# A change to a kernel

A Trainium2 kernel in Tile for eight cores. Each change is traced through the code before it is run; then its result is given, and at the end why.

## The inputs

From the reference program:

~~~python
kernel_name = 'mk_flamingo_gated_d1_seqx_r2_1efce2'
~~~

The reference program's inputs, by name, type and shape, before any split over the cores:

~~~text
x: bfloat16 [16, 100, 512]
ctx_1024: bfloat16 [16, 722, 512]
g_xattn: bfloat16 [1]
g_ffn: bfloat16 [1]
L0_xattn_w_sim: bfloat16 [1536]
L0_xattn_b_sim: bfloat16 [1]
L0_xattn_W_qv: bfloat16 [2048, 512]
L0_xattn_b_qv: bfloat16 [512]
L0_ffn_q_w: bfloat16 [512, 512]
L0_ffn_q_b: bfloat16 [512]
L0_ffn_k_w: bfloat16 [512, 256]
L0_ffn_k_b: bfloat16 [256]
L0_ffn_v_w: bfloat16 [512, 256]
L0_ffn_v_b: bfloat16 [256]
L0_ffn_o_w: bfloat16 [512, 512]
L0_ffn_o_b: bfloat16 [512]
L0_ffn_router_w: bfloat16 [512, 8]
L0_ffn_router_b: bfloat16 [8]
L0_ffn_w1: bfloat16 [8, 512, 1024]
L0_ffn_b1: bfloat16 [8, 1024]
L0_ffn_w2: bfloat16 [8, 1024, 512]
L0_ffn_b2: bfloat16 [8, 512]
~~~

## The kernel

This version passes the check below. Lines that stand in the diff are not repeated here, as marked.

~~~python
import concourse.bass as bass
import concourse.tile as tile
from concourse import mybir
from concourse.kernels.custom_comms.operand import get_peer_info
from concourse.libnrt import ArmIdentity
BF = mybir.dt.bfloat16
F32 = mybir.dt.float32
AF = mybir.ActivationFunctionType
ALU = mybir.AluOpType
AX = mybir.AxisListType
ET_ = mybir.EngineType
CORES = ("core_a", "core_b", "hbm")
# ... lines 13 to 19 stand in the diff
    nc = tc.nc
    out = outs[0]
    V, S, G, P = nc.vector, nc.scalar, nc.gpsimd, nc.tensor
    D = nc.sync.dma_start
    with tc.sbuf_pool(name="sb", bufs=1) as sb, tc.psum_pool(name="ps", bufs=1) as psp:
# ... lines 25 to 33 stand in the diff
        V.memset(ones[:], 1.0)
        ident = t("ident", [128, 128])
        identf = t("identf", [128, 128], F32)
        V.memset(ident[:], 0.0)
        V.memset(identf[:], 0.0)
        for idt in (ident, identf):
            G.affine_select(out=idt[:], in_=idt[:], compare_op=ALU.not_equal, fill=1.0, base=0,
# ... lines 41 to 47 stand in the diff
        for b in range(2):
            va = t(f"vaug{b}", [T, 16, 17])
            G.memset(va[:], 1.0)
            vaug.append(va)
        lom = t("lom", [128, 1], F32)
        pidx = t("pidx", [128, 1], mybir.dt.int32)
        G.iota(pidx[:], pattern=[[0, 1]], base=0, channel_multiplier=1)
        V.tensor_scalar(out=pidx[:], in0=pidx[:], scalar1=4, scalar2=1, op0=ALU.logical_shift_right, op1=ALU.bitwise_and)
        V.tensor_copy(out=lom[:], in_=pidx[:])
# ... lines 57 to 78 stand in the diff
        D(out=kwc[:], in_=ins["L0_ffn_k_w"].rearrange("(k p) n -> p k n", p=128))
        for u in range(2):
            D(out=line[0:1, QBO:QBO + 512].rearrange("o (h u c) -> o h u c", u=2, c=16)[:, :, u, :],
              in_=ins["L0_ffn_q_b"].rearrange("(o h c) -> o h c", o=1, c=32)[:, :, 0:16])
            D(out=line[0:1, KBO:KBO + 512].rearrange("o (h u c) -> o h u c", u=2, c=16)[:, :, u, :],
              in_=ins["L0_ffn_k_b"].rearrange("(o h c) -> o h c", o=1, c=16))
        vw = t("vw", [128, 4, 256])
        D(out=vw[:], in_=ins["L0_ffn_v_w"].rearrange("(k p) n -> p k n", p=128))
        D(out=line[0:1, VBO:VBO + 256], in_=row2(ins["L0_ffn_v_b"]))
        ow = t("ow", [128, 2, 512])
        D(out=ow[:], in_=ins["L0_ffn_o_w"][0:256, :].rearrange("(k p) n -> p k n", p=128))
        rw = t("rw", [128, 4, 8])
        D(out=rw[:], in_=ins["L0_ffn_router_w"].rearrange("(k p) n -> p k n", p=128))
        D(out=line[0:1, RBO:RBO + 8], in_=row2(ins["L0_ffn_router_b"]))
        rows2 = t("rows2", [68, 128])
        D(out=rows2[0:4, :], in_=ins["L0_ffn_o_b"].rearrange("(r c) -> r c", c=128))
        D(out=rows2[4:68, :], in_=ins["L0_ffn_b1"].rearrange("e (r c) -> (e r) c", c=128))
        b2_sb = t("b2_sb", [8, 512])
        D(out=b2_sb[:], in_=ins["L0_ffn_b2"][:, :])
        def load_expert(e, nm):
            w1 = sb.tile([128, 4, 1024], BF, name=f"w1_{nm}", tag="w1", bufs=5)
            D(out=w1[:], in_=ins["L0_ffn_w1"][e].rearrange("(k p) n -> p k n", p=128))
            w2 = sb.tile([128, 8, 512], BF, name=f"w2_{nm}", tag="w2", bufs=5)
            D(out=w2[:], in_=ins["L0_ffn_w2"][e].rearrange("(k p) n -> p k n", p=128))
            return w1, w2
        W2C, W3C = 4, 8
        OB, B1 = 0, 4
        cols = t("cols", [128, 12], F32)
        colsb = t("colsb", [128, 4])
        cols2 = t("cols2", [128, 68], F32)
        tg = t("tg", [128, 4], F32)
        def junk(n):
            for _ in range(n):
                pj = bank("junk", [128, 512])
                P.matmul(pj[:], lhsT=ones[:, 0:128], rhs=ones[:, 0:512], start=True, stop=True)
        def ln_stats(src, nm):
            st = t(f"st_{nm}", [T, 6], F32)
            mv = t(f"mv_{nm}", [T, 2], F32)
            V.bn_stats(out=st[:], in_=src)
            V.bn_aggr(out=mv[:], in_=st[:])
            rs = t(f"rs_{nm}", [T, 1], F32)
            V.tensor_scalar(out=rs[:], in0=mv[:, 1:2], scalar1=1e-5, scalar2=None, op0=ALU.add)
            G.tensor_tensor(out=rs[:], in0=rs[:], in1=mhalf[0:T, :], op=ALU.pow)
# ... lines 122 to 134 stand in the diff
        def enc_tr(b):
            pt = bank(f"encp{b}", [128, 4, T], BF)
            for k in range(4):
                P.transpose(pt[:, k, :], enc[b][:, k * 128:(k + 1) * 128], ident[0:T, 0:T])
            for k in range(4):
                if k < 2:
                    V.tensor_scalar(out=encS[b][:, k], in0=pt[:, k], scalar1=cols[:, W3C + k:W3C + k + 1],
                                    scalar2=cols[:, W2C + k:W2C + k + 1], op0=ALU.mult, op1=ALU.add)
                else:
# ... lines 144 to 149 stand in the diff
            for tt in (2 * q, 2 * q + 1):
                n = 128 if tt < 5 else 82
                o = (tt % 2) * 128
                for k in range(4):
# ... lines 154 to 168 stand in the diff
                n = 128 if tt < 5 else 82
                P.transpose(pe[0:n, tt, :], En[b][:, tt * 128:tt * 128 + n], ident[0:T, 0:T])
            V.tensor_copy(out=ET[b][:, 0:3, :], in_=pe[:, 0:3, :])
            S.copy(out=ET[b][:, 3:5, :], in_=pe[:, 3:5, :])
            S.copy(out=ET[b][0:82, 5, :], in_=pe[0:82, 5, :])
        def hq_mm(b):
            ph = bank(f"hqp{b}", [128, 4, T])
            for k in range(4):
# ... lines 177 to 189 stand in the diff
            pr = bank(f"rt{b}", [T, 1])
            for k in range(4):
                P.matmul(pr[:], lhsT=encT[b][:, k, :], rhs=colsb[:, k:k + 1], start=k == 0, stop=k == 3)
            V.tensor_scalar(out=m[b][:], in0=nm[b][:], scalar1=-1.0, scalar2=tg[0:T, 2:3], op0=ALU.mult, op1=ALU.add)
            V.tensor_tensor(out=r[b][:], in0=pr[:], in1=m[b][:], op=ALU.add)
            V.tensor_copy(out=rb[b][:], in_=r[b][:].to_broadcast([T, 128]))
        ecol = pair("ecol", [T, 1])
        def prow_mm(b):
            prow = bank(f"rrow{b}", [128, T])
            P.matmul(prow[:], lhsT=rb[b][:], rhs=identf[0:T, 0:T], start=True, stop=True)
            nR = t(f"nR{b}", [128, 1], F32)
            V.tensor_reduce(out=nR[:], in_=prow[:], axis=AX.X, op=ALU.max, negate=True)
            S.activation(out=ecol[b][:], in_=r[b][:], func=AF.Exp, bias=nR[0:T, :])
        def hc_mm(b):
            phc = bank(f"hcp{b}", [128, 5])
            for k in range(4):
                P.matmul(phc[:, k:k + 1], lhsT=enc[b][:, k * 128:(k + 1) * 128], rhs=ecol[b][:], start=True, stop=True)
            P.matmul(phc[:, 4:5], lhsT=ones[0:T, 0:128], rhs=ecol[b][:], start=True, stop=True)
            rS = t(f"rS{b}", [128, 1], F32)
# ... lines 209 to 237 stand in the diff
        QT, KT, mT = pair("QT", [128, 4, T]), pair("KT", [128, 4, T]), t("mT", [128, 4, 2, T])
        aoT = pair("aoT", [128, 2, T])
        nm16 = pair("nm16_", [T, 4, 4])
        psts, EA, aon = ([[None] * 4 for _ in range(2)] for _ in range(3))
        def dup():
            for u in range(2):
                if u:
                    G.tensor_copy(out=qd[:, :, :, 1, :], in_=qd[:, :, :, 0, :])
                G.tensor_copy(out=kd[:, :, :, u, :], in_=kwc[:].rearrange("p k (h c) -> p k h c", c=16))
        def hs_tr(b):
            pt = bank(f"hsp{b}", [128, 4, T], BF)
            for k in range(4):
                P.transpose(pt[:, k, :], hss[b][:, k * 128:(k + 1) * 128], ident[0:T, 0:T])
            S.copy(out=hsT[b][:, 0:2, :], in_=pt[:, 0:2, :])
            V.tensor_copy(out=hsT[b][:, 2:4, :], in_=pt[:, 2:4, :])
        def q_mm(b):
            pq = bank(f"pq{b}", [128, 4, T])
            for tt in range(4):
                P.matmul(pq[:, tt], lhsT=line[:, QBO + tt * 128:QBO + (tt + 1) * 128], rhs=ones[:, 0:T], start=True, stop=False)
                for k in range(4):
                    P.matmul(pq[:, tt], lhsT=qd[:, k, 4 * tt:4 * tt + 4].rearrange("p h u c -> p (h u c)"), rhs=hsT[b][:, k, :], start=False, stop=k == 3)
            qhi = t(f"qhi{b}", [128, 4, T])
            S.copy(out=qhi[:], in_=pq[:])
            V.scalar_tensor_tensor(out=QT[b][:], in0=qhi[:], scalar=lom[:], in1=pq[:], op0=ALU.mult, op1=ALU.add)
        def k_mm(b):
            pk = bank(f"pk{b}", [128, 4, T])
            for tt in range(4):
                P.matmul(pk[:, tt], lhsT=line[:, KBO + tt * 128:KBO + (tt + 1) * 128], rhs=ones[:, 0:T], start=True, stop=False)
                for k in range(4):
                    P.matmul(pk[:, tt], lhsT=kd[:, k, 4 * tt:4 * tt + 4].rearrange("p h u c -> p (h u c)"), rhs=hsT[b][:, k, :], start=False, stop=k == 3)
            S.copy(out=KT[b][:], in_=pk[:])
        def v_mm(b):
            pv = bank(f"pv{b}", [T, 256])
            P.matmul(pv[:], lhsT=ones[:, 0:T], rhs=line[:, VBO:VBO + 256], start=True, stop=False)
# ... lines 272 to 304 stand in the diff
                for tt in range(4):
                    h = 4 * tt + a
                    P.matmul(pao[:, h, :], lhsT=EA[b][a][:, tt, :], rhs=vaug[b][:, h, :], start=True, stop=True)
            rec = t(f"rec{b}", [T, 16], F32)
            V.reciprocal(out=rec[:], in_=pao[:, :, 16])
            aon[b] = t(f"aon{b}", [T, 256])
            V.tensor_tensor(out=aon[b][:].rearrange("p (h c) -> p h c", c=16), in0=pao[:, :, 0:16], in1=rec[:].unsqueeze(2).to_broadcast([T, 16, 16]), op=ALU.mult)
        def ao_tr(b):
            pa = bank(f"aoTp{b}", [128, 2, T], BF)
            for k in range(2):
                P.transpose(pa[:, k, :], aon[b][:, k * 128:(k + 1) * 128], ident[0:T, 0:T])
            V.tensor_copy(out=aoT[b][:], in_=pa[:])
        def pm_mm(b):
            for hf in range(2):
                pm = bank(f"pm{b}{hf}", [128, 2, T])
                for u in range(2):
                    tt = 2 * hf + u
                    for k in range(2):
                        P.matmul(pm[:, u], lhsT=ow[:, k, tt * 128:(tt + 1) * 128], rhs=aoT[b][:, k, :], start=k == 0, stop=k == 1)
                for u in range(2):
                    tt = 2 * hf + u
                    if hf == 0:
                        S.activation(out=mT[:, tt, b, :], in_=pm[:, u], func=AF.Identity, bias=cols2[:, OB + tt:OB + tt + 1])
                    else:
                        V.tensor_scalar(out=mT[:, tt, b, :], in0=pm[:, u], scalar1=cols2[:, OB + tt:OB + tt + 1], scalar2=None, op0=ALU.add)
        comb = pair("comb", [T, 8])
        cb = t("cb", [128, 8, 2, T])
        combT = pair("combT", [8, T])
        def router(b):
            pl = bank(f"pl{b}", [T, 8])
# ... lines 335 to 350 stand in the diff
        def cb_mm(b, e0):
            pcb = bank(f"pcb{b}{e0}", [128, 4, T])
            for u in range(4):
                P.matmul(pcb[:, u, :], lhsT=comb[b][:, e0 + u:e0 + u + 1].to_broadcast([T, 128]), rhs=ident[0:T, 0:T], start=True, stop=True)
            V.tensor_copy(out=cb[:, e0:e0 + 4, b, :], in_=pcb[:])
        def combt_mm(b):
            pct = bank(f"pct{b}", [8, T], BF)
            P.transpose(pct[:], comb[b][:], ident[0:T, 0:T])
            V.tensor_copy(out=combT[b][:], in_=pct[:])
# ... lines 360 to 366 stand in the diff
                acc_mm(b, dt_, b2_sb[:, dt_ * 128:(dt_ + 1) * 128], combT[b][:], False)
        pend = []
        def drain_one(last=()):
            w2, f, hw, bs = pend.pop(0)
            for b in bs:
                for dt_ in range(4):
                    acc_mm(b, dt_, w2[:, f, dt_ * 128:(dt_ + 1) * 128], hw[:, b - bs[0], :], b in last)
        def h1_mm(nm_, w1, e, f, bs):
            nb = len(bs)
            p1 = bank(f"h{nm_}_{f}", [128, nb, T])
# ... lines 377 to 383 stand in the diff
            hw = sb.tile([128, 2, T], BF, name=f"hw{nm_}_{f}", tag="hw", bufs=6)
            V.tensor_tensor(out=hw[:, 0:nb, :], in0=g1[:, 0:nb, :], in1=cb[:, e, bs[0]:bs[0] + nb, :], op=ALU.mult)
# ... lines 386 to 399 stand in the diff
            colp = bank("colp", [128, 12], BF)
# ... lines 401 to 428 stand in the diff
            v_mm(0)
# ... lines 430 to 511 stand in the diff
        rows_out = out.rearrange("(r b) t d -> t b r d", r=8)
        with tc.collective(replica_groups=[list(range(8))], shared_outs=[every[:]], sems=2) as cc:
            cc.wait_entry_barrier(synchronizes=[every[:]])
            for arm in tc.SwitchCoreId([ET_.Pool, ET_.SP], n=128):
                rk = arm.logical % 8
                dst = place[arm.logical - rk]
                if rk:
                    peer = get_peer_info(arm.pa, dst)
                    for b in range(2):
                        cc.remote_dma(every[:, b, rk, :], mine[b][:], remote_sem=cc.sems[b], pid=peer.peer_pid,
                                      routing_id=peer.peer_routing_id, dma_engine_mask=peer.peer_dma_mask)
                else:
                    n = sum(bin(get_peer_info(place[arm.logical + q], dst).peer_dma_mask).count("1") for q in range(1, 8))
                    for b in range(2):
                        D(out=rows_out[:, b, 0:1], in_=mine[b][:].unsqueeze(1))
                        cc.wait_inc(cc.sems[b], n, acquire=[every[:, b]], block_collective=True)
                        D(out=rows_out[:, b, 1:8], in_=every[:, b, 1:8, :])
~~~

## The check

Each version is built for the chip and then run in the instruction-level simulator with its race detector on. The run must end, and the outputs must be finite and agree with the reference within bounds. A version can fail by a data race, a semaphore race, a deadlock, NaN or inf, wrong values, a read of memory that it has not written, or a refusal by the build. The simulator fills memory that was never written with NaN and refuses most reads of bytes that still belong to an earlier tile. Tile gives a tile its slot at its first write; tiles of one tag take their slots in the order in which the code first writes them, while other ready work may be reordered; a deadlock over slots is found when the kernel is built.

## Change 1, to the kernel above

~~~diff
--- before.py
+++ after.py
@@ -13,7 +13,7 @@
 T = 100
 L = 722
 NE = 8
-SOLO = 3
+SOLO = 2
 def input_shard_spec():
     return {"x": (CORES, None, None), "ctx_1024": (CORES, None, None)}
 def kernel(tc, ins, outs):
@@ -25,9 +25,7 @@
         def t(name, shape, dt=BF):
             return sb.tile(shape, dt, name=name)
         def bank(name, shape, dt=F32):
-            return psp.tile(shape, dt, name=name, tag="w", bufs=4)
-        def bank2(name, shape):
-            return psp.tile(shape, F32, name=name, tag="d", bufs=2)
+            return psp.tile(shape, dt, name=name, tag="w", bufs=8)
         def row2(ap):
             return ap.rearrange("(o c) -> o c", o=1)
         ones = t("ones", [128, 512])
@@ -41,7 +39,7 @@
                             pattern=[[-1, 128]], channel_multiplier=1)
         mhalf = t("mhalf", [128, 1], F32)
         V.memset(mhalf[:], -0.5)
-        BQ, QBO, KBO, VBO, RBO, GO, LW = 0, 512, 1024, 1536, 1792, 1800, 1804
+        BQ, QBO, KBO, VBO, RBO, LW = 0, 512, 1024, 1536, 1792, 1800
         line = t("line", [128, LW])
         G.memset(line[:], 0.0)
         vaug = []
@@ -57,22 +55,24 @@
         V.tensor_scalar(out=lom[:], in0=lom[:], scalar1=-1.0, scalar2=None, op0=ALU.mult)
         x_sb = [t(f"x{b}", [T, 512]) for b in range(2)]
         D(out=x_sb[0][:], in_=ins["x"][0])
+        D(out=x_sb[1][:], in_=ins["x"][1])
         rows = t("rows", [12, 128])
+        grow = t("grow", [1, 4])
+        S.dma_start(out=grow[:, 0:1], in_=row2(ins["g_xattn"]))
+        S.dma_start(out=grow[:, 1:2], in_=row2(ins["g_ffn"]))
         S.dma_start(out=rows[:], in_=ins["L0_xattn_w_sim"].rearrange("(r c) -> r c", c=128))
         ctx_sb = [t(f"ctx{b}", [128, 6, 512]) for b in range(2)]
         def load_ctx(b):
             D(out=ctx_sb[b][:, 0:5, :], in_=ins["ctx_1024"][b, 0:640, :].rearrange("(p t) d -> p t d", t=5))
             D(out=ctx_sb[b][0:82, 5, :], in_=ins["ctx_1024"][b, 640:722, :])
         load_ctx(0)
-        D(out=x_sb[1][:], in_=ins["x"][1])
         D(out=line[0:1, BQ:BQ + 512], in_=row2(ins["L0_xattn_b_qv"]))
-        D(out=line[0:1, GO:GO + 1], in_=row2(ins["g_xattn"]))
-        D(out=line[0:1, GO + 1:GO + 2], in_=row2(ins["g_ffn"]))
-        D(out=line[0:1, GO + 2:GO + 3], in_=row2(ins["L0_xattn_b_sim"]))
+        D(out=grow[:, 2:3], in_=row2(ins["L0_xattn_b_sim"]))
         wqv = sb.tile([128, 16, 512], BF, name="wqv", tag="big")
         for i in range(4):
+            if i == 1:
+                load_ctx(1)
             D(out=wqv[:, 4 * i:4 * i + 4, :], in_=ins["L0_xattn_W_qv"][512 * i:512 * i + 512, :].rearrange("(k p) n -> p k n", p=128))
-        load_ctx(1)
         qw = t("qw", [128, 4, 512])
         D(out=qw[:], in_=ins["L0_ffn_q_w"].rearrange("(k p) n -> p k n", p=128))
         kwc = t("kwc", [128, 4, 256])
@@ -122,13 +122,15 @@
             return mv, rs
         def pair(name, shape, dt=BF):
             return [t(f"{name}{b}", shape, dt) for b in range(2)]
-        encT, encS, hqT, ehqT, ehcT, hsT = (pair(n, [128, 4, T]) for n in ("encT", "encS", "hqT", "ehqT", "ehcT", "hsT"))
+        encT, encS, encG, hqT, ehqT, ehcT, hsT = (pair(n, [128, 4, T]) for n in ("encT", "encS", "encG", "hqT", "ehqT", "ehcT", "hsT"))
         enc = pair("enc", [T, 512])
         ctxT = pair("ctxT", [128, 4, L])
-        nm, m, rsum, rinv, r = (pair(n, [T, 1], F32) for n in ("nm", "m", "rsum", "rinv", "r"))
+        nm, m, rinv, r = (pair(n, [T, 1], F32) for n in ("nm", "m", "rinv", "r"))
+        nmh, rsum = pair("nmh", [T, 2], F32), pair("rsum", [T, 2], F32)
         E, En = pair("E", [T, L]), pair("En", [T, L])
         ET = pair("ET", [128, 6, T])
-        sims, ys, x2s, bases, hss = ([None] * 2 for _ in range(5))
+        sims = [[None] * 2 for _ in range(2)]
+        ys, x2s, bases, hss = ([None] * 2 for _ in range(4))
         def do_enc(b):
             mv, rs = ln_stats(x_sb[b][:], f"x{b}")
             V.tensor_scalar(out=enc[b][:], in0=x_sb[b][:], scalar1=mv[:, 0:1], scalar2=rs[:], op0=ALU.subtract, op1=ALU.mult)
@@ -144,6 +146,8 @@
                     S.activation(out=encS[b][:, k], in_=pt[:, k], func=AF.Identity, scale=cols[:, W3C + k:W3C + k + 1],
                                  bias=cols[:, W2C + k:W2C + k + 1])
             S.copy(out=encT[b][:], in_=pt[:])
+        def enc_gate(b):
+            V.tensor_scalar(out=encG[b][:], in0=encT[b][:], scalar1=tg[:, 0:1], scalar2=None, op0=ALU.mult)
         def ctx_group(b, q):
             wdt = 256 if q < 2 else 210
             pc = bank(f"ctxp{b}_{q}", [128, 4, 256], BF)
@@ -154,15 +158,18 @@
                     P.transpose(pc[:, k, o:o + n], ctx_sb[b][0:n, tt, k * 128:(k + 1) * 128], ident[0:n, 0:n])
             V.tensor_copy(out=ctxT[b][:, 0:2, q * 256:q * 256 + wdt], in_=pc[:, 0:2, 0:wdt])
             S.copy(out=ctxT[b][:, 2:4, q * 256:q * 256 + wdt], in_=pc[:, 2:4, 0:wdt])
-        def sim_mm(b):
-            sims[b] = bank2(f"sim{b}", [T, 2, 512])
-            for h in range(2):
-                for k in range(4):
-                    P.matmul(sims[b][:, h, 0:361], lhsT=encS[b][:, k, :], rhs=ctxT[b][:, k, h * 361:(h + 1) * 361], start=k == 0, stop=k == 3)
-            V.tensor_reduce(out=nm[b][:], in_=sims[b][:, :, 0:361], axis=AX.XY, op=ALU.max, negate=True)
-            S.activation(out=E[b][:].rearrange("p (h c) -> p h c", h=2), in_=sims[b][:, :, 0:361], func=AF.Exp, bias=nm[b][:], accum_out=rsum[b][:])
-            V.reciprocal(out=rinv[b][:], in_=rsum[b][:])
-            V.tensor_scalar(out=En[b][:], in0=E[b][:], scalar1=rinv[b][:], scalar2=None, op0=ALU.mult)
+        def sim_mm(b, h):
+            sims[b][h] = bank(f"sim{b}{h}", [T, 361])
+            for k in range(4):
+                P.matmul(sims[b][h][:], lhsT=encS[b][:, k, :], rhs=ctxT[b][:, k, h * 361:(h + 1) * 361], start=k == 0, stop=k == 3)
+            V.tensor_reduce(out=nmh[b][:, h:h + 1], in_=sims[b][h][:], axis=AX.X, op=ALU.max, negate=True)
+            if h == 1:
+                V.tensor_tensor(out=nm[b][:], in0=nmh[b][:, 0:1], in1=nmh[b][:, 1:2], op=ALU.min)
+                for u in range(2):
+                    S.activation(out=E[b][:, u * 361:(u + 1) * 361], in_=sims[b][u][:], func=AF.Exp, bias=nm[b][:], accum_out=rsum[b][:, u:u + 1])
+                V.tensor_tensor(out=rinv[b][:], in0=rsum[b][:, 0:1], in1=rsum[b][:, 1:2], op=ALU.add)
+                V.reciprocal(out=rinv[b][:], in_=rinv[b][:])
+                V.tensor_scalar(out=En[b][:], in0=E[b][:], scalar1=rinv[b][:], scalar2=None, op0=ALU.mult)
         def et_mm(b):
             pe = bank(f"ETp{b}", [128, 6, T], BF)
             for tt in range(6):
@@ -177,13 +184,14 @@
                 for tt in range(6):
                     n = 128 if tt < 5 else 82
                     P.matmul(ph[:, k, :], lhsT=ctx_sb[b][0:n, tt, k * 128:(k + 1) * 128], rhs=ET[b][0:n, tt, :], start=tt == 0, stop=tt == 5)
-            S.copy(out=hqT[b][:], in_=ph[:])
-            V.tensor_tensor(out=ehqT[b][:], in0=ph[:], in1=encT[b][:], op=ALU.mult)
+            S.activation(out=hqT[b][:], in_=ph[:], func=AF.Copy, scale=tg[:, 0:1])
+            V.tensor_tensor(out=ehqT[b][:], in0=ph[:], in1=encG[b][:], op=ALU.mult)
         def gates():
             gp = bank("gp", [128, 3])
-            P.matmul(gp[:], lhsT=ones[:, 0:128], rhs=line[:, GO:GO + 3], start=True, stop=True)
+            P.matmul(gp[:], lhsT=ones[0:1, 0:128], rhs=grow[:, 0:3], start=True, stop=True)
             S.activation(out=tg[:, 0:2], in_=gp[:, 0:2], func=AF.Tanh)
             V.tensor_copy(out=tg[:, 2:3], in_=gp[:, 2:3])
+            V.tensor_scalar(out=line[0:1, BQ:BQ + 512], in0=line[0:1, BQ:BQ + 512], scalar1=tg[0:1, 0:1], scalar2=None, op0=ALU.mult)
             V.tensor_scalar(out=tg[:, 3:4], in0=tg[:, 1:2], scalar1=0.3, scalar2=None, op0=ALU.mult)
         rb = pair("rb", [T, 128], F32)
         def r_mm(b):
@@ -209,29 +217,31 @@
             V.reciprocal(out=rS[:], in_=phc[:, 4:5])
             hc = t(f"hc{b}", [128, 4], F32)
             V.tensor_scalar(out=hc[:], in0=phc[:, 0:4], scalar1=rS[:], scalar2=None, op0=ALU.mult)
-            V.tensor_tensor(out=ehcT[b][:], in0=encT[b][:], in1=hc[:].unsqueeze(2).to_broadcast([128, 4, T]), op=ALU.mult)
+            V.tensor_tensor(out=ehcT[b][:], in0=encG[b][:], in1=hc[:].unsqueeze(2).to_broadcast([128, 4, T]), op=ALU.mult)
         def y_part(b, part, kidx, stop=False):
             for k in range(4):
                 P.matmul(ys[b][:], lhsT=part[b][:, k, :], rhs=wqv[:, kidx + k, :], start=False, stop=stop and k == 3)
         def y_begin(b):
             ys[b] = bank(f"y{b}", [T, 512])
-            P.matmul(ys[b][:], lhsT=ones[:, 0:T], rhs=line[:, BQ:BQ + 512], start=True, stop=False)
-            y_part(b, encT, 0)
+            P.matmul(ys[b][:], lhsT=ident[0:T, 0:T], rhs=x_sb[b][:], start=True, stop=False)
+            P.matmul(ys[b][:], lhsT=ones[:, 0:T], rhs=line[:, BQ:BQ + 512], start=False, stop=False)
+            y_part(b, encG, 0)
         def x2_ln(b):
-            x2 = t(f"x2_{b}", [T, 512], F32)
-            V.scalar_tensor_tensor(out=x2[:], in0=ys[b][:], scalar=tg[0:T, 0:1], in1=x_sb[b][:], op0=ALU.mult, op1=ALU.add)
-            mv, rs = ln_stats(x2[:], f"y{b}")
+            mv, rs = ln_stats(ys[b][:], f"y{b}")
             hs = t(f"hs{b}", [T, 512])
-            V.tensor_scalar(out=hs[:], in0=x2[:], scalar1=mv[:, 0:1], scalar2=rs[:], op0=ALU.subtract, op1=ALU.mult)
-            x2s[b], hss[b] = (x2, mv, rs), hs
+            for u in range(2):
+                c = slice(u * 256, u * 256 + 256)
+                V.tensor_scalar(out=hs[:, c], in0=ys[b][:, c], scalar1=mv[:, 0:1], scalar2=rs[:], op0=ALU.subtract, op1=ALU.mult)
+            x2s[b], hss[b] = (mv, rs), hs
         def base_ops(b):
-            x2, mv, rs = x2s[b]
+            mv, rs = x2s[b]
             ab = t(f"ab{b}", [T, 2], F32)
             G.tensor_tensor(out=ab[:, 1:2], in0=rs[:], in1=tg[0:T, 1:2], op=ALU.mult)
             G.tensor_scalar(out=ab[:, 0:1], in0=ab[:, 1:2], scalar1=1.0, scalar2=None, op0=ALU.add)
             G.tensor_tensor(out=ab[:, 1:2], in0=ab[:, 1:2], in1=mv[:, 0:1], op=ALU.mult)
+            G.tensor_scalar(out=ab[:, 1:2], in0=ab[:, 1:2], scalar1=-1.0, scalar2=None, op0=ALU.mult)
             base = t(f"base{b}", [T, 512], F32)
-            G.tensor_scalar(out=base[:], in0=x2[:], scalar1=ab[:, 0:1], scalar2=ab[:, 1:2], op0=ALU.mult, op1=ALU.subtract)
+            S.activation(out=base[:], in_=ys[b][:], func=AF.Identity, scale=ab[:, 0:1], bias=ab[:, 1:2])
             bases[b] = base
         qd = qw[:].rearrange("p k (h u c) -> p k h u c", u=2, c=16)
         kd = t("kd", [128, 4, 16, 2, 16])
@@ -272,33 +282,23 @@
             for k in range(4):
                 P.matmul(pv[:], lhsT=hsT[b][:, k, :], rhs=vw[:, k, :], start=False, stop=k == 3)
             S.copy(out=vaug[b][:, :, 0:16], in_=pv[:].rearrange("p (h c) -> p h c", c=16))
-        def s_mm(b, g):
-            psn = bank2(f"S{b}{g}", [T, 2, 512])
-            for a2 in range(2):
-                a = 2 * g + a2
-                for tt in range(4):
-                    P.matmul(psn[:, a2, tt * T:(tt + 1) * T], lhsT=QT[b][32 * a:32 * a + 32, tt, :], rhs=KT[b][32 * a:32 * a + 32, tt, :], start=True, stop=True)
-            V.tensor_reduce(out=nm16[b][:, 2 * g:2 * g + 2, :], in_=psn[:, :, 0:400].rearrange("p a (q s) -> p a q s", q=4), axis=AX.X, op=ALU.max, negate=True)
-        def st_mm(b, g):
-            for a in (2 * g, 2 * g + 1):
-                pst = bank(f"ST{b}{a}", [T, 4, T])
-                psts[b][a] = pst
-                for tt in range(4):
-                    P.matmul(pst[:, tt, :], lhsT=KT[b][32 * a:32 * a + 32, tt, :], rhs=QT[b][32 * a:32 * a + 32, tt, :], start=tt == 0, stop=False, skip_group_check=True)
-        def mx_mm(b, g):
-            for a in (2 * g, 2 * g + 1):
-                pst = psts[b][a]
-                for tt in range(4):
-                    P.matmul(pst[:, tt, :], lhsT=nm16[b][:, a, tt:tt + 1].to_broadcast([T, T]), rhs=ident[0:T, 0:T], start=False, stop=tt == 3, skip_group_check=True)
-                EA[b][a] = sb.tile([T, 4, T], BF, name=f"EA{b}{a}", tag="EA", bufs=4)
-                if b == 0:
-                    S.activation(out=EA[b][a][:], in_=pst[:], func=AF.Exp, scale=0.25)
-                else:
-                    th = sb.tile([T, 4, T], F32, name=f"th{a}", tag="th", bufs=2)
-                    S.activation(out=th[:], in_=pst[:], func=AF.Tanh, scale=0.125)
-                    V.tensor_scalar(out=th[:], in0=th[:], scalar1=-1.0, scalar2=1.0, op0=ALU.mult, op1=ALU.add)
-                    V.reciprocal(out=th[:], in_=th[:])
-                    V.tensor_scalar(out=EA[b][a][:], in0=th[:], scalar1=2.0, scalar2=-1.0, op0=ALU.mult, op1=ALU.add)
+        def s_mm(b, a):
+            psn = bank(f"S{b}{a}", [T, 4, T])
+            for tt in range(4):
+                P.matmul(psn[:, tt, :], lhsT=QT[b][32 * a:32 * a + 32, tt, :], rhs=KT[b][32 * a:32 * a + 32, tt, :], start=True, stop=True)
+            V.tensor_reduce(out=nm16[b][:, a, :], in_=psn[:], axis=AX.X, op=ALU.max, negate=True)
+        def st_mm(b, a):
+            pst = bank(f"ST{b}{a}", [T, 4, T])
+            psts[b][a] = pst
+            for tt in range(4):
+                P.matmul(pst[:, tt, :], lhsT=KT[b][32 * a:32 * a + 32, tt, :], rhs=QT[b][32 * a:32 * a + 32, tt, :], start=tt == 0, stop=False, skip_group_check=True)
+        last_exp = [None]
+        def mx_mm(b, a):
+            pst = psts[b][a]
+            for tt in range(4):
+                P.matmul(pst[:, tt, :], lhsT=nm16[b][:, a, tt:tt + 1].to_broadcast([T, T]), rhs=ident[0:T, 0:T], start=False, stop=tt == 3, skip_group_check=True)
+            EA[b][a] = t(f"EA{b}{a}", [T, 4, T])
+            last_exp[0] = S.activation(out=EA[b][a][:], in_=pst[:], func=AF.Exp, scale=0.25)
         def av_mm(b):
             pao = bank(f"ao{b}", [T, 16, 17])
             for a in range(4):
@@ -335,16 +335,15 @@
             P.matmul(pl[:], lhsT=ones[:, 0:T], rhs=line[:, RBO:RBO + 8], start=True, stop=False)
             for k in range(4):
                 P.matmul(pl[:], lhsT=mT[:, k, b, :], rhs=rw[:, k, :], start=False, stop=k == 3)
-            top, ex, msk = (t(f"{n}{b}", [T, 8], F32) for n in ("top", "ex", "msk"))
-            zs, sm = (t(f"{n}{b}", [T, 1], F32) for n in ("zs", "sm"))
+            top, ex, msk, den = (t(f"{n}{b}", [T, 8], F32) for n in ("top", "ex", "msk", "den"))
+            zs, sm, hm = (t(f"{n}{b}", [T, 1], F32) for n in ("zs", "sm", "hm"))
             V.max(out=top[:], in_=pl[:])
-            V.tensor_scalar(out=ex[:], in0=pl[:], scalar1=top[:, 0:1], scalar2=0.5, op0=ALU.subtract, op1=ALU.mult)
-            S.activation(out=ex[:], in_=ex[:], func=AF.Tanh)
-            V.tensor_scalar(out=ex[:], in0=ex[:], scalar1=-1.0, scalar2=1.0, op0=ALU.mult, op1=ALU.add)
-            V.reciprocal(out=ex[:], in_=ex[:])
-            V.tensor_scalar(out=ex[:], in0=ex[:], scalar1=2.0, scalar2=-1.0, op0=ALU.mult, op1=ALU.add)
+            V.tensor_scalar(out=hm[:], in0=top[:, 0:1], scalar1=-0.5, scalar2=None, op0=ALU.mult)
+            S.activation(out=ex[:], in_=pl[:], func=AF.Tanh, scale=0.5, bias=hm[:])
+            V.tensor_scalar(out=den[:], in0=ex[:], scalar1=-1.0, scalar2=1.0, op0=ALU.mult, op1=ALU.add)
+            V.reciprocal(out=den[:], in_=den[:])
+            V.scalar_tensor_tensor(out=ex[:], in0=ex[:], scalar=1.0, in1=den[:], op0=ALU.add, op1=ALU.mult, accum_out=zs[:])
             V.scalar_tensor_tensor(out=msk[:], in0=pl[:], scalar=top[:, 1:2], in1=ex[:], op0=ALU.is_ge, op1=ALU.mult, accum_out=sm[:])
-            V.tensor_reduce(out=zs[:], in_=ex[:], axis=AX.X, op=ALU.add)
             V.scalar_tensor_tensor(out=sm[:], in0=zs[:], scalar=1e-8, in1=sm[:], op0=ALU.mult, op1=ALU.add)
             V.reciprocal(out=sm[:], in_=sm[:])
             V.tensor_scalar(out=comb[b][:], in0=msk[:], scalar1=sm[:], scalar2=None, op0=ALU.mult)
@@ -360,7 +359,7 @@
         accs = {}
         begun = [False, False]
         def acc_mm(b, dt_, lhsT, rhs, stop):
-            P.matmul(accs["a"][:, b, dt_ * T:(dt_ + 1) * T], lhsT=lhsT, rhs=rhs, start=not begun[b], stop=stop, skip_group_check=True)
+            P.matmul(accs[b][:, dt_ * T:(dt_ + 1) * T], lhsT=lhsT, rhs=rhs, start=not begun[b], stop=stop, skip_group_check=True)
             begun[b] = True
         def b2_mm(b):
             for dt_ in range(4):
@@ -377,7 +376,8 @@
             for k in range(4):
                 P.matmul(p1[:], lhsT=w1[:, k, f * 128:(f + 1) * 128], rhs=mT[:, k, bs[0]:bs[0] + nb, :], start=k == 0, stop=k == 3)
             g1 = sb.tile([128, 2, T], BF, name=f"g{nm_}_{f}", tag="g1", bufs=6)
-            S.activation(out=g1[:, 0:nb, :], in_=p1[:], func=AF.Gelu, bias=cols2[:, B1 + e * 8 + f:B1 + e * 8 + f + 1])
+            with tc.issue_after(last_exp[0].ins):
+                S.activation(out=g1[:, 0:nb, :], in_=p1[:], func=AF.Gelu, bias=cols2[:, B1 + e * 8 + f:B1 + e * 8 + f + 1])
             return g1
         def hw_op(nm_, w2, e, f, bs, g1):
             nb = len(bs)
@@ -386,14 +386,14 @@
             pend.append((w2, f, hw, bs))
         mine = pair("mine", [T, 512])
         def finish(b):
-            moT = t(f"moT{b}", [128, 4, T])
-            flat = moT[:].rearrange("p a t -> p (a t)")
-            V.tensor_copy(out=flat[:, 0:200], in_=accs["a"][:, b, 0:200])
-            S.copy(out=flat[:, 200:400], in_=accs["a"][:, b, 200:400])
+            moA, moB = t(f"moA{b}", [128, 2, T]), t(f"moB{b}", [128, 2, T])
+            V.tensor_copy(out=moA[:].rearrange("p a t -> p (a t)"), in_=accs[b][:, 0:200])
+            S.copy(out=moB[:].rearrange("p a t -> p (a t)"), in_=accs[b][:, 200:400])
             po = bank(f"po{b}", [T, 512], BF)
             for k in range(4):
-                P.transpose(po[:, k * 128:(k + 1) * 128], moT[:, k, :], ident[:])
+                P.transpose(po[:, k * 128:(k + 1) * 128], (moA, moB)[k // 2][:, k % 2, :], ident[:])
             V.scalar_tensor_tensor(out=mine[b][:], in0=po[:], scalar=tg[0:T, 3:4], in1=bases[b][:], op0=ALU.mult, op1=ALU.add)
+        ws = {e: load_expert(e, e) for e in range(NE)}
         with tc.manual_schedule(engines={ET_.PE, ET_.Pool}):
             junk(9)
             do_enc(0)
@@ -401,28 +401,41 @@
             P.transpose(colp[:], rows[:], ident[0:12, 0:12])
             V.tensor_copy(out=cols[:], in_=colp[:])
             V.tensor_copy(out=colsb[:], in_=colp[:, 0:4])
-            junk(2)
+            gates()
             enc_tr(0)
+            do_enc(1)
             for q in range(3):
                 ctx_group(0, q)
-            do_enc(1)
-            sim_mm(0)
             enc_tr(1)
-            gates()
+            sim_mm(0, 0)
+            sim_mm(0, 1)
+            enc_gate(0)
+            enc_gate(1)
             y_begin(0)
+            for q in range(3):
+                ctx_group(1, q)
             r_mm(0)
+            sim_mm(1, 0)
+            sim_mm(1, 1)
             et_mm(0)
             prow_mm(0)
+            y_begin(1)
             hq_mm(0)
+            r_mm(1)
             hc_mm(0)
-            dup()
+            prow_mm(1)
+            et_mm(1)
             y_part(0, hqT, 4)
+            hq_mm(1)
             y_part(0, ehqT, 8)
             y_part(0, ehcT, 12, True)
+            dup()
             x2_ln(0)
-            for q in range(3):
-                ctx_group(1, q)
-            sim_mm(1)
+            hc_mm(1)
+            y_part(1, hqT, 4)
+            y_part(1, ehqT, 8)
+            y_part(1, ehcT, 12, True)
+            x2_ln(1)
             hs_tr(0)
             q_mm(0)
             k_mm(0)
@@ -430,82 +443,66 @@
             colp2 = bank("colp2", [128, 68], BF)
             P.transpose(colp2[:], rows2[:], ident[0:68, 0:68])
             V.tensor_copy(out=cols2[:], in_=colp2[:])
-            y_begin(1)
-            s_mm(0, 0)
-            s_mm(0, 1)
+            hs_tr(1)
+            for a in range(4):
+                s_mm(0, a)
+            q_mm(1)
             st_mm(0, 0)
-            r_mm(1)
-            et_mm(1)
-            prow_mm(1)
-            hq_mm(1)
+            st_mm(0, 1)
+            k_mm(1)
             mx_mm(0, 0)
-            st_mm(0, 1)
-            hc_mm(1)
             mx_mm(0, 1)
-            y_part(1, hqT, 4)
-            y_part(1, ehqT, 8)
+            v_mm(1)
+            st_mm(0, 2)
+            st_mm(0, 3)
+            s_mm(1, 0)
+            s_mm(1, 1)
+            mx_mm(0, 2)
+            mx_mm(0, 3)
+            s_mm(1, 2)
+            s_mm(1, 3)
+            st_mm(1, 0)
+            st_mm(1, 1)
             av_mm(0)
+            mx_mm(1, 0)
+            mx_mm(1, 1)
+            ao_tr(0)
+            st_mm(1, 2)
+            st_mm(1, 3)
+            pm_mm(0)
+            mx_mm(1, 2)
+            mx_mm(1, 3)
+            router(0)
             dmy = t("dmy", [1, 1])
-            S.activation(out=dmy[:], in_=EA[0][3][0:1, 0, 0:1], func=AF.Gelu)
-            y_part(1, ehcT, 12, True)
-            x2_ln(1)
-            ao_tr(0)
-            pm_mm(0)
-            router(0)
-            base_ops(0)
-            base_ops(1)
-            accs["a"] = bank2("acc", [128, 2, 512])
-            ws = {}
-            for e in range(NE):
-                ws[e] = load_expert(e, e)
-            side = [
-                lambda: hs_tr(1), lambda: q_mm(1), lambda: k_mm(1), lambda: v_mm(1), lambda: None, lambda: s_mm(1, 0), lambda: st_mm(1, 0),
-                lambda: s_mm(1, 1), lambda: mx_mm(1, 0), lambda: st_mm(1, 1), lambda: mx_mm(1, 1), lambda: None,
-                lambda: None, lambda: None, lambda: av_mm(1), lambda: None, lambda: ao_tr(1), lambda: None, lambda: pm_mm(1), lambda: None, lambda: router(1), lambda: None,
-            ]
-            pre = []
-            for f in range(4):
-                pre.append(h1_mm("0", ws[0][0], 0, f, (0,)))
-                side.pop(0)()
-            cb_mm(0, 0)
-            cb_mm(0, 4)
-            for f in range(4):
-                hw_op("0", ws[0][1], 0, f, (0,), pre[f])
-            combt_mm(0)
-            for e in range(SOLO):
-                for f in range(8):
-                    if e == 0 and f < 4:
-                        continue
-                    hw_op(f"{e}", ws[e][1], e, f, (0,), h1_mm(f"{e}", ws[e][0], e, f, (0,)))
-                    drain_one()
-                    if e == 1 and f == 0:
-                        b2_mm(0)
-                    if side:
-                        side.pop(0)()
-            while side:
-                side.pop(0)()
-            cb_mm(1, 4)
-            cb_mm(1, 0)
-            combt_mm(1)
-            for e in range(SOLO, NE):
-                for f in range(8):
-                    hw_op(f"{e}", ws[e][1], e, f, (0, 1), h1_mm(f"{e}", ws[e][0], e, f, (0, 1)))
-                    drain_one()
-            again = {e: load_expert(e, f"r{e}") for e in range(SOLO)}
-            for e in range(SOLO):
-                for f in range(8):
-                    hw_op(f"r{e}", again[e][1], e, f, (1,), h1_mm(f"r{e}", again[e][0], e, f, (1,)))
-                    first = e * 8 + f
-                    if len(pend) > 4 or first == 0:
-                        drain_one((0,) if pend[0][3] == (0, 1) and pend[1][3] == (1,) else ())
-                    else:
-                        drain_one((0,) if len(pend) > 1 and pend[0][3] == (0, 1) and pend[1][3] == (1,) else ())
-                    if first == 0:
-                        b2_mm(1)
-                    if first == 7:
+            with tc.issue_after(last_exp[0].ins):
+                S.activation(out=dmy[:], in_=EA[1][3][0:1, 0, 0:1], func=AF.Gelu)
+            for b in range(2):
+                base_ops(b)
+                accs[b] = bank(f"acc{b}", [128, 4 * T])
+            av_mm(1)
+            side = [lambda: ao_tr(1), lambda: pm_mm(1), lambda: router(1), lambda: (cb_mm(0, 0), cb_mm(0, 4)), lambda: None, lambda: None, lambda: None, lambda: None,
+                    lambda: combt_mm(0), lambda: None, lambda: None, lambda: (cb_mm(1, 0), cb_mm(1, 4), combt_mm(1)), lambda: b2_mm(0), lambda: b2_mm(1)]
+            LAG = 4
+            todo = [(e, f, (b,)) for b in range(2) for e in range(SOLO) for f in range(8)]
+            todo += [(e, f, (0, 1)) for e in range(SOLO, NE - 1) for f in range(8)]
+            todo += [(NE - 1, f, (b,)) for b in range(2) for f in range(8)]
+            wait = []
+            last = {0: len(todo) - 9, 1: len(todo) - 1}
+            done = 0
+            for i in range(len(todo) + LAG):
+                if i < len(todo):
+                    e, f, bs = todo[i]
+                    wait.append((f"{e}b{bs[0]}", ws[e][1], e, f, bs, h1_mm(f"{e}b{bs[0]}", ws[e][0], e, f, bs)))
+                if side:
+                    side.pop(0)()
+                if i >= 3:
+                    while wait:
+                        hw_op(*wait.pop(0))
+                if i >= LAG:
+                    drain_one(tuple(b for b in range(2) if last[b] == done))
+                    if done == last[0]:
                         finish(0)
-            while pend:
-                drain_one((1,) if len(pend) == 1 else ())
+                    done += 1
             finish(1)
         every = sb.tile([T, 2, 8, 512], BF, name="every", tag="big")
         place = {a.logical: a.pa for a in (ArmIdentity(k, n=128) for k in range(128))}
~~~

### Trace

1. Hunks in order.
   - SOLO 3→2. `bank` goes from 4 to 8 slots of tag "w", and the two-bank tag "d" is gone.
   - `line` loses its three gate columns (LW 1800). A new `grow` [1,4] holds them. Loads of x, ctx and wqv are reordered.
   - New tiles are `encG`, `nmh` and `rsum` [T,2]. `sims` becomes one bank per half.
   - `sim_mm(b,h)`, `hqT`, `ehqT`, `ehcT` and `gates` change: the xattn gate is folded into the operands.
   - `y_begin` adds x through `ident`. `x2_ln` and `base_ops` read `ys[b]` in PSUM.
   - `s_mm`, `st_mm` and `mx_mm` work per `a`. EA gets its own eight tiles, and the batch-1 Tanh path goes.
   - `router` is rewritten. `accs[b]` is one bank per batch. Gelu sits under `tc.issue_after`. `finish` uses moA and moB.
   - Weights load once, before the manual block, and a new order with a LAG loop follows.

2. Space. PSUM was 4 + 2×2 = 8 banks; now it is 8×1. The largest "w" tile is `ctxp`, 4×256×2 = 2048 bytes, exactly one bank; `ys` is 512×4 = 2048. In SBUF, encG adds 1600 bytes and four more EA tiles 3200. The th slots (2×1600) and the x2 tiles (2×2048) go. Net change is downward.

3. Gates. `grow` columns 0 and 1 arrive from the ACT queue and column 2 from SP. The matmul reads `grow[:, 0:3]`, all written, with K=1 on `ones[0:1, 0:128]`, so each partition of `gp` gets the three values. `tg` columns 0 to 3 are then set before any other use, since `gates()` precedes `enc_tr(0)`. The `line` bias is scaled in place in row 0 only; rows 1 to 127 stay at the memset zero. RBO+8 = 1800 = LW, so no index runs over.

4. Is the folded gate algebra the same? Old: x2 = g·(b + encT·W0 + hq·W1 + enc·hq·W2 + enc·hc·W3) + x. New: `ident.T @ x_sb` gives x; the scaled bias gives g·b; encG = g·enc; `hqT` is scaled by `tg[:, 0:1]`; `ehqT` is unscaled `ph` times encG; `ehcT` is encG times hc. Each term carries g exactly once. `enc_gate(b)` precedes both `y_begin` calls. `r_mm` keeps `encT`, ungated, as before. The Trainium skill allows ACTIVATE a per-partition scale pointer, and a Copy takes PSUM input.

5. sim. `ctx_group` fills 256+256+210 = 722 columns before `sim_mm(b,0)`. `nm` is the min of the two negated maxima, which is the negated overall max. The two Exp calls write columns 0:361 and 361:722 with `accum_out` into separate `rsum` columns, added before the reciprocal. Both `nmh` columns are written by the time h==1 reads them.

6. LayerNorm and base. bn_stats and both hs halves read `ys` in PSUM on VectorE, one PSUM input each. In `base_ops`, Pool touches only `rs`, `tg`, `mv` and `ab`, all SBUF. The base is ys·(1+rs·g) − rs·g·mean, through ScalarE Identity with scale and bias pointers; the sign flip on `ab[:, 1:2]` matches the removed subtract. GpSimd never sees PSUM, which the Trainium skill's PSUM page forbids it.

7. Do long-lived `y0` and `y1` starve the eight slots while PE is in program order? They are held until `base_ops`, leaving six.
   - Around `st_mm(0,0)`, `st_mm(0,1)`, `k_mm(1)`: two ST banks plus pk1 are live, total 5 with older ones draining through V or S.
   - Around `st_mm(1,0)`, `st_mm(1,1)`, `av_mm(0)`: y0, y1, ST10, ST11, ao0 are 5.
   - Around `st_mm(1,2)`, `st_mm(1,3)`, `pm_mm(0)`: y0, y1, ST12, ST13 and two pm banks are 6.

   The other banks, except the first `sim` bank of each batch, which its Exp holds until the matmuls of `sim_mm(b, 1)` just behind it, have readers that depend only on earlier PE work, so they free without later PE instructions. In the loop only acc0 and acc1 stay, leaving six for h1 tiles and side work. No cycle forms.

8. Attention groups. Each ST bank gets `start=tt == 0` once, then other columns overwrite clear bits, then the `mx_mm` matmuls accumulate; the last carries `stop`. Between `st_mm` and `mx_mm` of one `a` stand other banks only. `nm16[b][:, a, :]` is written by `s_mm(b,a)` before every `mx_mm(b,a)`: s(1,3) precedes mx(1,0). Could different row tiles write one bank at once? Each `a` has its own bank in `s_mm` and `st_mm`. The K=100 `mx_mm` on an ST bank follows a K=32 group, with `k_mm(1)`, `s_mm(1,0)` and `s_mm(1,1)`, `av_mm(0)` or `pm_mm(0)` work in between. The skill says matmuls start and complete in program order, and the collision of two TensorE writes that its PSUM page measures is between row tiles of one tiling mode; a K=32 and a K=100 matmul are not in one mode.

9. Exp for batch 1: scores minus max at scale 0.25 go to `EA[1][a]`, the same form as batch 0. The tanh identity removed was (1+t)/(1−t) = exp, so values match.

10. Router. hm = −0.5·top; ex = tanh(0.5·pl + hm); den = 1/(1−ex); (ex+1)·den = exp(pl−top), with `accum_out` giving zs. The `msk` line already accumulates with op1=mult, and `zs` is read after. All eight columns of each tile are written. ex ≤ 0, so 1−ex ≥ 1 and no infinity arises.

11. Expert loop. todo: 2·2·8 = 32, then 5·8 = 40, then 16: length 88; last = {0: 79, 1: 87}.
    - i=0..3: h1 of expert 0, batch 0; side runs ao_tr(1), pm_mm(1), router(1), then cb_mm(0,0) and cb_mm(0,4) at i=3. hw_op starts at i=3, after that pop, so `cb` for batch 0 is written. g1 live 4, hw live 4, at most 5 of 6 slots.
    - i=4: h1, hw, first drain; acc0 is begun with start.
    - i=8: combt_mm(0); i=11: cb and combT of batch 1; i=12 and 13: b2_mm(0), b2_mm(1). acc1 is begun by b2_mm(1).
    - i=16: first batch-1 hw_op; cb for it dates from i=11, and mT from i=1.
    - i=32: pairs, both `cb` halves present.
    - i=83: done = 79, item (7,7,(0,)) drains with stop; `finish(0)`. i=91: done = 87 stops batch 1, then `finish(1)`.

    Every expert reaches both batches once. Each accumulator has its own bank, so one start cannot clear the other's bits.

12. Weight slots: five per tag, eight loads. Expert 5 waits for expert 0, last read when item 23 drains at i=27; expert 5 is first needed at item 56. Expert 7 waits for expert 2, drained by i=43, needed at item 72. SP has no other load in between that compute needs, since all earlier D calls are traced before `ws`. The old code likewise traced eight loads before their readers; the move outside `manual_schedule` touches SP, which is not in its engine set. No deadlock follows from the printed lines.

13. `tc.issue_after(last_exp[0].ins)`: by the first Gelu, last_exp is mx_mm(1,3)'s Exp, which depends only on earlier PE work. The edge runs from a later to an earlier ACT instruction, so no cycle arises.

14. `finish`: moA takes accumulator columns 0:200 (dt 0, 1), moB 200:400; `k // 2` and `k % 2` select accordingly. V and S reads of one bank are serialized by Tile's bank tracking. `every` reuses "big" after `wqv`'s last read; the exchange is untouched.

15. Weighing. No definite fault. The riskiest new access is `base_ops` reading `ys[b]` late from PSUM, which could starve the slots; six remaining banks with early readers close it. Residual doubt lies in the loads moved ahead of the manual block and in unseen lines. The forecast is a pass.

Verdict before the run: it passes the check (chance of passing: 80 in 100).

### Result

The version passed the check.

## Why change 1 passed

A near version read memory that it had not written, or went out of bounds:

~~~text
concourse.bass_interp.WorkerFailure: Worker process crashed during simulation: 1 (exit code 1), 2 (exit code 1), 3 (exit code 1), 4 (exit code 1), 5 (exit code 1), 6 (exit code 1), 7 (exit code 1), 8 (exit code 1)
Worker 1 raised RuntimeError: Attempt to read data for sbuf tensor cb_225 (id: 85) accessed memory that's uninitialized
(The other workers' errors are in this exception's `raised`, and on stderr.)
~~~

From that version to this one:

~~~diff
--- before.py
+++ after.py
@@ -14,5 +14,5 @@
 L = 722
 NE = 8
-SOLO = 1
+SOLO = 2
 def input_shard_spec():
     return {"x": (CORES, None, None), "ctx_1024": (CORES, None, None)}
@@ -482,5 +482,5 @@
             av_mm(1)
             side = [lambda: ao_tr(1), lambda: pm_mm(1), lambda: router(1), lambda: (cb_mm(0, 0), cb_mm(0, 4)), lambda: None, lambda: None, lambda: None, lambda: None,
-                    lambda: combt_mm(0), lambda: (cb_mm(1, 0), cb_mm(1, 4), combt_mm(1)), lambda: b2_mm(0), lambda: b2_mm(1)]
+                    lambda: combt_mm(0), lambda: None, lambda: None, lambda: (cb_mm(1, 0), cb_mm(1, 4), combt_mm(1)), lambda: b2_mm(0), lambda: b2_mm(1)]
             LAG = 4
             todo = [(e, f, (b,)) for b in range(2) for e in range(SOLO) for f in range(8)]
~~~

The place most easily broken is the order between the writes of `cb` and the first `hw_op` that reads them. `hw_op` multiplies by `cb[:, e, bs[0]:bs[0] + nb, :]`, and only `cb_mm(b, e0)` writes that tile.

In this version `SOLO = 2` gives 16 items for batch 0, so the first batch-1 item is `todo[16]`, and its `hw_op` is traced at i=16. The side list pops one entry per trip, before the `hw_op` calls. `lambda: (cb_mm(1, 0), cb_mm(1, 4), combt_mm(1))` is its twelfth entry and runs at i=11, five trips earlier. For batch 0, `cb_mm(0, 0), cb_mm(0, 4)` runs at i=3, the trip at which `if i >= 3` first lets `hw_op` run.

The near version had `SOLO = 1`, so batch 1 began at `todo[8]`, while its `cb_mm(1, ...)` was the tenth entry, at i=9. The `hw_op` at i=8 was traced one trip before the writer and read an unwritten half of `cb`; the message names `cb_225` as uninitialized. Tile takes dependencies from traced accesses, so a later write cannot serve an earlier read. That rule rests on the code order and the message.

On a chip. No chip run of this version is shown, and a pass in the simulator leaves that open.

The trace in hindsight. The forecast was right. Step 11 decided it: side entries counted against the `hw_op` trips, batch 1 written at i=11 and first read at i=16.

Step 7 holds on a recount: around `st_mm(1,0)`, `st_mm(1,1)`, `av_mm(0)` the live banks are y0, y1, ST10, ST11 and ao0, and around `st_mm(0,0)`, `st_mm(0,1)`, `k_mm(1)` they are y0, y1, two ST banks and pk1, five each.

Step 15 names `base_ops` as riskiest; the near version's fault puts the narrower margin at `cb`, which step 11 had closed. The run settles the slot doubt and the loads moved ahead of the manual block, for the build and simulator. Step 12's reading of SP rests on the printed `engines={ET_.PE, ET_.Pool}` and on the printed order of the loads.

To carry over. When a software-pipelined loop pops side work by trip and a constant such as `SOLO` sets which item comes first, count the trip at which each writer is popped and the trip of the first reader, for each batch.
